# A change to a kernel

A Trainium2 kernel in raw Bass. Each change is traced through the code before it is run; then its result is given, and at the end why.

## The inputs

From the reference program:

~~~python
kernel_name = 'mk_adj_resnorm_d1_adj_r2_ecdd06'
_drawn_inputs = setup_inputs
def setup_inputs(seed: int=0):
    np.random.seed(seed)
    _w = jnp.asarray
    def _rec_inputs():
        import jax
        import jax.numpy as jnp
        _gk = jax.random.key(seed)
        x = 7.22e-05 + 1 * jax.random.normal(jax.random.fold_in(_gk, 1), (4096, 512), jnp.float32)
        _w = (1.0 + jnp.arange(4096, dtype=jnp.float32)) ** (-0.5)
        _w = _w / _w.mean()
        _pij = jnp.clip(0.000488281 * _w[:, None] * _w[None, :], 0.0, 1.0)
        _a = jax.random.uniform(jax.random.fold_in(_gk, 2), (4096, 4096)) < _pij
        _af = _a.astype(jnp.float32)
        adj = _af
        return (x, adj)
    x, adj = _rec_inputs()
    def _L0_gnn_setup():
        import jax, jax.numpy as jnp
        import numpy as np
        N = 4096
        D = 512
        key = jax.random.key(seed)
        ks = jax.random.split(key, 13)
        w_scale = 1.0 / np.sqrt(D)
        inp = {'query': jax.random.normal(ks[0], (N, D), dtype=jnp.float32), 'key': jax.random.normal(ks[1], (N, D), dtype=jnp.float32), 'value': jax.random.normal(ks[2], (N, D), dtype=jnp.float32), 'adj_matrix': jax.random.randint(ks[3], (N, N), 0, 2).astype(jnp.float32), 'Wq': jax.random.normal(ks[4], (D, D), dtype=jnp.float32) * w_scale, 'bq': jax.random.normal(ks[5], (D,), dtype=jnp.float32) * 0.01, 'Wk': jax.random.normal(ks[6], (D, D), dtype=jnp.float32) * w_scale, 'bk': jax.random.normal(ks[7], (D,), dtype=jnp.float32) * 0.01, 'Wv': jax.random.normal(ks[8], (D, D), dtype=jnp.float32) * w_scale, 'bv': jax.random.normal(ks[9], (D,), dtype=jnp.float32) * 0.01, 'Wm': jax.random.normal(ks[10], (D, D), dtype=jnp.float32) * w_scale, 'bm': jax.random.normal(ks[11], (D,), dtype=jnp.float32) * 0.01}
        return inp
    _L0_gnn_all = _L0_gnn_setup()
    _L0_gnn_in = {k: v for k, v in _L0_gnn_all.items() if k in ('key', 'value', 'Wq', 'bq', 'Wk', 'bk', 'Wv', 'bv', 'Wm', 'bm')}
    del _L0_gnn_all
    return {'x': x, 'adj': adj, 'L0_gnn_key': _L0_gnn_in['key'], 'L0_gnn_value': _L0_gnn_in['value'], 'L0_gnn_Wq': _L0_gnn_in['Wq'], 'L0_gnn_bq': _L0_gnn_in['bq'], 'L0_gnn_Wk': _L0_gnn_in['Wk'], 'L0_gnn_bk': _L0_gnn_in['bk'], 'L0_gnn_Wv': _L0_gnn_in['Wv'], 'L0_gnn_bv': _L0_gnn_in['bv'], 'L0_gnn_Wm': _L0_gnn_in['Wm'], 'L0_gnn_bm': _L0_gnn_in['bm']}
def setup_inputs(seed=0):
    import zlib
    import numpy as np
    out = dict(_drawn_inputs(seed))
    spreads = {}
    factors = {'L0_gnn_bq': 61.364, 'L0_gnn_bk': 64.0, 'L0_gnn_bv': 6.99, 'L0_gnn_bm': 6.509}
    for name, (base, spread) in spreads.items():
        noise = np.random.default_rng([zlib.crc32(name.encode()), seed]).standard_normal(out[name].shape)
        drawn = base * np.exp(spread * noise) if base else spread * noise
        out[name] = jnp.asarray(drawn.astype(out[name].dtype))
    for name, factor in factors.items():
        out[name] = (out[name] * factor).astype(out[name].dtype)
    return out
~~~

## The kernel

This version passes the check below. Parts that the changes do not touch are left out, as marked.

~~~python
from contextlib import ExitStack, contextmanager
import concourse.bass as bass
from concourse import mybir
F32 = mybir.dt.float32
BF16 = mybir.dt.bfloat16
I32 = mybir.dt.int32
ALU = mybir.AluOpType
ACT = mybir.ActivationFunctionType
AX_X = mybir.AxisListType.X
P = 128
N = 4096
D = 512
DC = D // P
T = N // P
HT = T // 2
G8 = P // HT
GK = N // G8
CH = 3
SLOTS = CH * P
GS = SLOTS // G8
SPC = P // G8
MAXR = -(-GK // GS)
NB = N // 512
HALVES = 2 * T
KV = 3
INV_SCALE = 1.0 / float(N) ** 0.5
MASKED = -1e9
TINY = 1e-5
C_ID = 0
C_DESC = C_ID + P
C_GRP = C_DESC + GK
C_SEL = C_GRP + P
C_BK = C_SEL + HT
C_BA = C_BK + 1
C_THR = C_BA + T
C_NEG = C_THR + MAXR - 1
C_EPS = C_NEG + 1
C_CUT = C_EPS + 1
C_B = C_CUT + T
C_ALL = C_B + 3 * DC
@contextmanager
def strided(eng, start, stop, step):
    with eng.Fori(0, (stop - start) // step) as m:
        yield m * step + start
def build(nc, adj_tiles, adj_cols, kv_rows, value, x, xT, wq, wk, wv, wmT, bm, consts, out):
    with ExitStack() as ctx:
        def sb(name, shape, dt=F32):
            return ctx.enter_context(nc.sbuf_tensor(name, shape, dt))
        def sem(name):
            return ctx.enter_context(nc.semaphore(name))
        bank = [ctx.enter_context(nc.psum_tensor(f"bank{i}", [P, 512], F32)) for i in range(8)]
        cst = sb("cst", [P, C_ALL])
        ident = cst[:, C_ID:C_ID + P]
        descending = cst[:, C_DESC:C_DESC + GK]
        group_mask = cst[:, C_GRP:C_GRP + P].rearrange("p (g s) -> p g s", g=G8)
        cut_select = cst[0:3 * T, C_CUT:C_CUT + T]
        tile_select = cst[:, C_SEL:C_SEL + HT]
        qT = sb("qT", [P, DC, N])
        G = sb("G", [P, DC, D])
        beta = sb("beta", [P, D])
        vsum = sb("vsum", [P, D])
        ones = sb("ones", [P, P])
        left = sb("left", [P, 2, GK])
        c_cols = sb("c_cols", [P, T])
        c_cuts = sb("c_cuts", [P, 3, T])
        c_cut = sb("c_cut", [P, T], BF16)
        c_rows = sb("c_rows", [3 * T, P], BF16)
        ones_bf = sb("ones_bf", [3 * T, P], BF16)
        slots = sb("slots", [P, 2, GS])
        index = sb("index", [P, T, 2 * CH], I32)
        neg_max = sb("neg_max", [P, T])
# ... lines 72 to 74 left out
        O = sb("O", [P, T, D])
# ... lines 76 to 81 left out
        kv = sb("kv", [P, KV, CH, 2 * D])
# ... lines 83 to 87 left out
        beta_row = kv_flat[0:1, 4096:4096 + D]
        bm_row = kv_flat[0:1, 4608:4608 + D]
        adj_g = sb("adj_g", [P, KV, CH, P])
        keyT = sb("keyT", [P, CH, D])
        v_acc = keyT[:, 0:2, :].rearrange("p c d -> p (c d)")
        c_part = keyT[:, 2, :]
        work = sb("work", [P, 2064])
        prodT = work[:, 0:2 * SLOTS].rearrange("p (b s) -> p b s", b=2)
        probT = work[:, 2 * SLOTS:4 * SLOTS].rearrange("p (b s) -> p b s", b=2)
        score = work[:, 4 * SLOTS:5 * SLOTS]
        M = work[:, 0:DC * D].rearrange("p (a d) -> p a d", a=DC)
        u_col = work[:, 2048:2052]
        w_col = work[:, 2052:2056]
        kappa = work[:, 2056:2057]
        c_tile = sb("c_tile", [P, 2, P], BF16)
        one_hot = c_tile[:, :, :].rearrange("p b r -> p (b r)")
        index_now = sb("index_now", [P, KV, 2 * CH], I32)
        chunk_max = sb("chunk_max", [P, 2])
        new_max = sb("new_max", [P, 2])
        alpha = sb("alpha", [P, 2])
        p_rest = sb("p_rest", [P, 2])
        p_sum = sb("p_sum", [P, 2])
        l_add = sb("l_add", [P, 2])
        spread = sb("spread", [P, CH, G8, SPC])
        x_buf = [kv_flat[:, i * 512:(i + 1) * 512] for i in range(4)]
        on_buf = [kv_flat[:, 3072 + i * 512:3072 + (i + 1) * 512] for i in range(2)]
        onT_buf = [kv_flat[:, 4096 + i * 512:4096 + (i + 1) * 512].rearrange("p (a r) -> p a r", a=DC)
# ... lines 115 to 128 left out
        filled = sem("filled")
# ... lines 130 to 141 left out
        c_sb = sem("c_sb")
        left_sb = sem("left_sb")
        lead_sb = sem("lead_sb")
        lead_ps = sem("lead_ps")
        kv_zeroed = sem("kv_zeroed")
        rounds_ready = sem("rounds_ready")
        took = sem("took")
        cuts_sb = sem("cuts_sb")
        spread_sb = sem("spread_sb")
        spread_ps = sem("spread_ps")
        index_ready = sem("index_ready")
        index_copied = sem("index_copied")
        gathered = [sem(f"gathered{i}") for i in range(KV)]
        keyT_ps = sem("keyT_ps")
        keyT_sb = sem("keyT_sb")
        c_ready = sem("c_ready")
        score_ps = sem("score_ps")
        prodT_sb = sem("prodT_sb")
        prod_ps = sem("prod_ps")
        abs_sb = sem("abs_sb")
        tiny_sb = sem("tiny_sb")
        masked = sem("masked")
# ... lines 164 to 173 left out
        pv_ps = sem("pv_ps")
# ... lines 175 to 189 left out
        rstd_sb = sem("rstd_sb")
        fin_sb = sem("fin_sb")
        stored = [sem(f"stored{i}") for i in range(2)]
        FILLS = 5
        TAKES = 4 * GS // 8
        x_tiles = x.rearrange("(r t) d -> t r d", t=T)
        out_tiles = out.rearrange("(r t) d -> t r d", t=T)
        v_rows = value.rearrange("(b p k) d -> b p (k d)", p=P, k=2)
        def one(ap, i):
            return ap[bass.ds(i, 1)].rearrange("a p n -> p (a n)")
        def cols(ap, start, n):
            return ap[:, bass.ds(start, n)]
        def wait_apart(eng, s, value):
            eng.wait_ge(s, value)
            eng.sem_inc(passed, 1)
        def tile_steps(eng, step):
            step(0, 0, 0, True, False, False)
            step(1, 0, 1, True, True, False)
            with eng.Fori(0, (T - 2) // 6) as m:
                for j in range(6):
                    step(m * 6 + (2 + j), m * 2 + (2 + j) // KV, 2 + j, True, True, True)
            step(T, T // KV, T % 6, False, True, True)
            step(T + 1, (T + 1) // KV, (T + 1) % 6, False, False, True)
        @contextmanager
        def more_rounds(eng):
            eng.wait_ge(rounds_ready, 1)
            n = eng.value_load(rounds_i[0:1, 0:1], min_val=0, max_val=MAXR - 1)
            with eng.If(n > 0):
                with eng.Fori(0, n) as m:
                    yield m + 1
        IN_BUF = [len(range(b, T, KV)) for b in range(KV)]
# ... lines 221 to 227 left out
            def load_values(b, i):
                sp.wait_ge(v_added, b + 1)
                sp.dma_start(v_buf[i], one(v_rows, b)).then_inc(v_in[i], 16)
            def load_xT(nb, j):
                sp.wait_ge(c_ps, nb + 1)
                sp.dma_start(xT_buf[j], xT[bass.ds(nb, 1)].rearrange("a p d n -> p (a d) n")
                             ).then_inc(xT_in[j], 16)
# ... lines 235 to 254 left out
            def store(t, s):
                sp.wait_ge(fin_sb, t + 1)
                sp.dma_start(one(out_tiles, t), fin_buf[s % 2]).then_inc(stored[s % 2], 16)
# ... lines 258 to 266 left out
        def _(pool):
            nc.gpsimd.memset(v_acc, 0.0).then_inc(v_added, 2)
            def add_values(start, stop):
                with strided(pool, start, stop, 2) as b:
                    for j in range(2):
                        pool.wait_ge(v_in[j], b * 8 + 16)
                        pool.wait_ge(v_added, b + (j + 2))
                        nc.gpsimd.tensor_tensor(v_acc, v_acc, v_buf[j], ALU.add).then_inc(v_added, 1)
            add_values(0, 6)
            pool.wait_ge(prep_ps, 2 * DC + 5)
            pool.wait_ge(prep_sb, 2 * DC + 5)
            nc.gpsimd.memset(kv_flat, 0.0).then_inc(kv_zeroed, 1)
            add_values(6, 2 * NB)
            pool.wait_ge(kv_zeroed, 1)
            def gather(r, t, b, wait):
                n = r * T + t
                if wait:
                    wait_apart(pool, prodT_sb, n - (KV - 1))
                nc.gpsimd.tensor_copy(index_now[:, b, :], index[:, bass.ds(t, 1), :].rearrange("p a c -> p (a c)")
                                      ).then_inc(index_copied, 1)
                wait_apart(pool, index_copied, n + 1)
                for c in range(CH):
                    pool.indirect_dma_start(
                        adj_g[:, b, c, :], None, adj_cols,
                        bass.IndirectOffsetOnAxis(index_now[:, b, CH + c:CH + c + 1], 0),
                    ).then_inc(gathered[b], 16)
                if wait:
                    wait_apart(pool, pv_ps, n - (KV - 1))
                for c in range(CH):
                    pool.indirect_dma_start(
                        kv[:, b, c, :], None, kv_rows,
                        bass.IndirectOffsetOnAxis(index_now[:, b, c:c + 1], 0),
                        bounds_check=N - 1, oob_is_err=False,
                    ).then_inc(gathered[b], 16)
            def gather_round(r):
                wait_apart(pool, index_ready, r * (4 * CH) + 2 * CH)
                for t in range(KV + 2):
                    gather(r, t, t % KV, t >= KV)
# ... lines 305 to 307 left out
                for t in range(HT - 2, HT + 1):
                    if t == HT:
                        wait_apart(pool, index_ready, r * (4 * CH) + 4 * CH)
                    gather(r, t, t % KV, True)
                with strided(pool, HT + 1, T, KV) as t:
# ... lines 313 to 323 left out
        def _(pe):
# ... lines 325 to 358 left out
            def project(nb, j, a):
                if a == 0:
                    pe.wait_ge(xT_in[j], nb * 8 + (16 - 8 * j))
                pe.wait_ge(q_sb, nb * DC + (a + 1))
                for d in range(DC):
                    mm = nc.tensor.matmul(bank[2 + a % 2][:, :], M[:, d, a * P:(a + 1) * P],
                                          xT_buf[j][:, d, :], start=(d == 0), stop=(d == DC - 1))
                mm.then_inc(q_ps, 1)
            def project_c(nb, j):
                pe.wait_ge(c_part_sb, nb * DC + DC)
                pe.wait_ge(c_sb, nb + 1)
                for k in range(4):
                    mm = nc.tensor.matmul(bank[4 + j][:, k:k + 1], c_part[:, k * P:(k + 1) * P], ones[:, 0:1],
                                          start=True, stop=True)
                mm.then_inc(c_ps, 1)
# ... lines 374 to 392 left out
            def block_step(nb, j, h):
                for a in range(DC):
                    project(nb - 1, 1 - j, a)
                    scan(nb, h, 2 * a)
                    scan(nb, h, 2 * a + 1)
                project_c(nb - 1, 1 - j)
# ... lines 399 to 403 left out
            def spread_slots(r, h):
                for c in range(CH):
                    pe.wait_ge(spread_sb, r * (2 * CH) + (h * CH + c + 1))
                    nc.tensor.matmul(bank[6 + h][:, c * HT:(c + 1) * HT],
                                     spread[:, c, :, :].rearrange("p g s -> p (g s)"), tile_select,
                                     start=True, stop=True).then_inc(spread_ps, 1)
# ... lines 410 to 413 left out
            project_c(NB - 1, 1)
            pe.wait_ge(v_added, 2 + 2 * NB)
            pe.wait_ge(lead_sb, 5)
            for k in range(2):
                mm = nc.tensor.matmul(bank[0][:, :], ones[:, :], v_acc[:, k * D:(k + 1) * D],
                                      start=(k == 0), stop=(k == 1))
            mm.then_inc(lead_ps, 1)
            nc.tensor.matmul(bank[1][0:1, 0:P], small[:, 42:43], ident, start=True, stop=True).then_inc(lead_ps, 1)
            pe.wait_ge(q_sb, NB * DC + 2)
            pe.wait_ge(c_sb, NB + 2)
            pe.wait_ge(cuts_sb, 6)
            nc.tensor.transpose(bank[2][0:3 * T, 0:P], c_cuts[:, :, :].rearrange("p c t -> p (c t)"), ident
                                ).then_inc(lead_ps, 1)
            spread_slots(0, 1)
            def attend(r):
                wait_apart(pe, index_ready, r * (4 * CH) + 4 * CH)
                def step(t, third, s, new, mid, old):
                    n, p = r * T + t, s % 2
                    def keys(c):
                        if not (s < 1 and c < 2):
                            pe.wait_ge(keyT_sb, n * CH + (c - 1))
                        ps = bank[4 + (s * CH + c) % 2]
                        for a in range(DC):
                            mm = nc.tensor.transpose(ps[:, a * P:(a + 1) * P], kv[:, s % KV, c, a * P:(a + 1) * P],
                                                     ident)
                        mm.then_inc(keyT_ps, 1)
                    def scores(c):
                        pe.wait_ge(keyT_sb, n * CH + (c + 1))
                        ps = bank[6 + p][:, c * P:(c + 1) * P]
                        for a in range(DC):
                            mm = nc.tensor.matmul(ps, keyT[:, c, a * P:(a + 1) * P], cols(qT[:, a, :], t * P, P),
                                                  start=False, stop=(a == DC - 1), skip_group_check=True)
                        return mm
                    def values(c):
                        return nc.tensor.matmul(bank[2 + p][:, :], probT[:, p, c * P:(c + 1) * P],
                                                kv[:, (s - 2) % KV, c, D:2 * D], start=(c == 0), stop=(c == CH - 1))
                    if old:
                        pe.wait_ge(probT_sb, n - 1)
                        if s >= 4:
                            pe.wait_ge(o_sb, n - 3)
                        for c in range(CH - 1):
                            values(c)
                    if mid:
                        pe.wait_ge(prodT_sb, n)
                        if s >= 2:
                            pe.wait_ge(masked, n - 1)
                        for c in range(CH):
                            mm = nc.tensor.transpose(bank[0][:, c * P:(c + 1) * P],
                                                     prodT[:, 1 - p, c * P:(c + 1) * P], ident)
                        mm.then_inc(prod_ps, 1)
                    if old:
                        values(CH - 1).then_inc(pv_ps, 1)
                    if new:
                        pe.wait_ge(gathered[s % KV], (r * IN_BUF[s % KV] + (third + 1)) * (32 * CH))
                        keys(0)
                        keys(1)
                    if new:
                        pe.wait_ge(c_ready, n + 1)
                        if s >= 2:
                            pe.wait_ge(prodT_sb, n - 1)
                        nc.tensor.matmul(bank[6 + p][:, 0:SLOTS], ones_bf[:, :],
                                         c_tile[0:3 * T, p, :].unsqueeze(1).broadcast_to([3 * T, CH, P]),
                                         start=True, stop=False, skip_group_check=True)
                        scores(0)
                        keys(2)
                        scores(1)
                    if mid:
                        pe.wait_ge(weight_sb, n)
                        if s >= 2:
                            pe.wait_ge(probT_sb, n - 1)
                        for c in range(CH):
                            mm = nc.tensor.transpose(bank[1][:, c * P:(c + 1) * P], score[:, c * P:(c + 1) * P], ident)
                        mm.then_inc(probT_ps, 1)
                    if new:
                        scores(2).then_inc(score_ps, 1)
                tile_steps(pe, step)
            attend(0)
            with more_rounds(pe) as r:
                spread_slots(r, 0)
                spread_slots(r, 1)
                attend(r)
            def out_step(t, s, new, old):
                if new:
                    pe.wait_ge(on_sb, t + 1)
                    if s >= 2:
                        pe.wait_ge(onT_sb, t - 1)
                    for a in range(DC):
                        mm = nc.tensor.transpose(bank[4 + s % 2][:, a * P:(a + 1) * P],
                                                 on_buf[s % 2][:, a * P:(a + 1) * P], ident)
                    mm.then_inc(onT_ps, 1)
                if old:
                    pe.wait_ge(onT_sb, t)
                    if s >= 3:
                        pe.wait_ge(y_sb, t - 2)
                    for a in range(DC):
                        mm = nc.tensor.matmul(bank[6 + s % 2][:, :], onT_buf[(s - 1) % 2][:, a, :], G[:, a, :],
                                              start=(a == 0), stop=(a == DC - 1))
                    mm.then_inc(y_ps, 1)
            for t in range(4):
                out_step(t, t, True, t >= 1)
# ... lines 514 to 518 left out
        def _(act):
            act.sem_inc(q_sb, 2)
            act.sem_inc(c_sb, 2)
            act.wait_ge(prep_sb, DC + 3)
            with strided(act, 0, NB, 2) as nb:
                for j in range(2):
                    for a in range(DC):
                        act.wait_ge(q_ps, nb * DC + (DC * j + a + 1))
                        nc.scalar.activation(cols(qT[:, a, :], nb * 512 + 512 * j, 512), bank[2 + a % 2][:, :],
                                             ACT.Identity, bias=u_col[:, a:a + 1]).then_inc(q_sb, 1)
                    act.wait_ge(c_ps, nb + (j + 3))
                    nc.scalar.activation(cols(c_cols, nb * 4 + 4 * j, 4), bank[4 + j][:, 0:4],
                                         ACT.Identity, bias=kappa).then_inc(c_sb, 1)
            def attend(r, first):
                def size_of_scores(n):
                    act.wait_ge(prod_ps, n)
                    nc.scalar.activation(score, bank[0][:, 0:SLOTS], ACT.Abs).then_inc(abs_sb, 1)
                def step(t, third, s, new, mid, old):
                    n, p = r * T + t, s % 2
                    def copy_keys(c):
                        act.wait_ge(keyT_ps, n * CH + (c + 1))
                        if s >= 1:
                            act.wait_ge(score_ps, n)
                        nc.scalar.activation(keyT[:, c, :], bank[4 + (s * CH + c) % 2][:, :], ACT.Copy
                                             ).then_inc(keyT_sb, 1)
                    if mid:
                        size_of_scores(n)
                    if new:
                        copy_keys(0)
                        copy_keys(1)
                    if mid:
                        q = 1 - p
                        act.wait_ge(new_max_sb, n)
                        if not first:
                            nc.scalar.activation(alpha[:, q:q + 1], cols(neg_max, t - 1, 1), ACT.Exp,
                                                 bias=new_max[:, q:q + 1], scale=-1.0).then_inc(alpha_sb, 1)
                        nc.scalar.activation(p_rest[:, q:q + 1], cst[:, C_NEG:C_NEG + 1], ACT.Exp,
                                             bias=new_max[:, q:q + 1]).then_inc(exp_sb, 1)
                        nc.scalar.activation(score, score, ACT.Exp, bias=new_max[:, q:q + 1],
                                             accum_out=p_sum[:, q:q + 1]).then_inc(exp_sb, 1)
                    if new:
                        copy_keys(2)
                    if mid:
                        act.wait_ge(probT_ps, n)
                        if s >= 3:
                            act.wait_ge(pv_ps, n - 2)
                        nc.scalar.activation(probT[:, q, :], bank[1][:, 0:SLOTS], ACT.Copy).then_inc(probT_sb, 1)
                tile_steps(act, step)
            attend(0, True)
            with more_rounds(act) as r:
                attend(r, False)
            act.wait_ge(rest_sb, 1)
            nc.scalar.activation(p_all, neg_max[:, :], ACT.Exp, bias=cst[:, C_NEG:C_NEG + 1]).then_inc(end_exp, 1)
            def out_step(t, s, new, old):
                if new:
                    act.wait_ge(onT_ps, t + 1)
                    if s >= 2:
                        act.wait_ge(y_ps, t - 1)
                    nc.scalar.activation(onT_buf[s % 2].rearrange("p a r -> p (a r)"), bank[4 + s % 2][:, :], ACT.Copy
                                         ).then_inc(onT_sb, 1)
                if old:
                    act.wait_ge(mean_sb, t - 1)
                    nc.scalar.activation(std[:, s % 2:s % 2 + 1], mean_var[:, s % 2, 1:2], ACT.Sqrt,
                                         bias=cst[:, C_EPS:C_EPS + 1]).then_inc(std_sb, 1)
            for t in range(4):
                out_step(t, t, True, t >= 2)
# ... lines 585 to 590 left out
        def _(dve):
            dve.sem_inc(joined_sb, 4)
            dve.sem_inc(stored[0], 16)
            dve.sem_inc(stored[1], 16)
            nc.vector.memset(ones[:, :], 1.0).then_inc(filled, 1)
            nc.vector.memset(ones_bf[:, :], 1.0).then_inc(filled, 1)
            nc.vector.memset(one_hot, 0.0).then_inc(filled, 1)
            dve.wait_ge(filled, 3)
            nc.vector.memset(one_hot[:, 127:128], 1.0).then_inc(filled, 1)
            dve.wait_ge(cst_in, 16)
            nc.vector.tensor_tensor(small[:, 0:DC], cst[:, C_B:C_B + DC], cst[:, C_B + DC:C_B + 2 * DC], ALU.mult
                                    ).then_inc(filled, 1)
            def join(k, i):
                dve.wait_ge(adj_in[i], (k - i) * 4 + 16)
                dve.wait_ge(joined_used, k + 1)
                nc.vector.tensor_scalar(joined[i % 2], adj_buf[i], 0.0, None, ALU.not_equal
                                        ).then_inc(joined_sb, 1)
            def project_c(nb, j):
                dve.wait_ge(xT_in[j], nb * 8 + (16 - 8 * j))
                dve.wait_ge(prep_sb, DC + 3)
                dve.wait_ge(c_ps, nb + 2)
                for d in range(DC):
                    if d == 0:
                        nc.vector.tensor_scalar(c_part, xT_buf[j][:, d, :], w_col[:, d:d + 1], None, ALU.mult
                                                ).then_inc(c_part_sb, 1)
                    else:
                        dve.wait_ge(c_part_sb, nb * DC + d)
                        nc.vector.scalar_tensor_tensor(c_part, xT_buf[j][:, d, :], w_col[:, d:d + 1], c_part,
                                                       ALU.mult, ALU.add).then_inc(c_part_sb, 1)
            def join_block(nb, j):
                for i in range(8):
                    join(nb * 8 + i, i % 4)
                    if i == 4:
                        project_c(nb - 1, 1 - j)
# ... lines 625 to 651 left out
            def number_joined(h):
                dve.wait_ge(joined_used, (h + 1) * (HALVES // 2) + 2)
                nc.vector.scalar_tensor_tensor(left[:, h, :], bank[h][:, :], 0.0, descending, ALU.is_gt, ALU.mult
                                               ).then_inc(lead_sb, 1)
                dve.wait_ge(lead_sb, 2 * h + 1)
                nc.vector.tensor_scalar(bank[h][:, :], left[:, h, :], 0.0, 0.0, ALU.is_gt, ALU.add,
                                        accum_out=small[:, 40 + h:41 + h]).then_inc(lead_sb, 1)
                dve.wait_ge(lead_sb, 2 * h + 2)
            def take(r, h):
                for i in range(0, GS, 8):
                    k = h * (TAKES // 2) + i // 4
                    if k:
                        wait_apart(dve, took, r * TAKES + k)
                    nc.vector.max(slots[:, h, i:i + 8], left[:, h, :]).then_inc(took, 1)
                    wait_apart(dve, took, r * TAKES + (k + 1))
                    nc.vector.match_replace(left[:, h, :], slots[:, h, i:i + 8], left[:, h, :], 0.0
                                            ).then_inc(took, 1)
                for c in range(CH):
                    nc.vector.tensor_tensor(spread[:, c, :, :], group_mask,
                                            slots[:, h, c * SPC:(c + 1) * SPC].unsqueeze(1)
                                            .broadcast_to([P, G8, SPC]), ALU.mult).then_inc(spread_sb, 1)
            def index_slots(r, h):
                dve.wait_ge(spread_ps, r * (2 * CH) + (h + 1) * CH)
                tiles = slice(h * HT, (h + 1) * HT)
                for c in range(CH):
                    v = bank[6 + h][:, c * HT:(c + 1) * HT]
                    nc.vector.tensor_scalar(index[:, tiles, c], v, -float(G8), cst[:, C_BK:C_BK + 1],
                                            ALU.mult, ALU.add).then_inc(index_ready, 1)
                    nc.vector.scalar_tensor_tensor(index[:, tiles, CH + c], v, -float(G8 * T),
                                                   cst[:, C_BA + h * HT:C_BA + (h + 1) * HT],
                                                   ALU.mult, ALU.add).then_inc(index_ready, 1)
            for nb in range(2, NB // 2):
                join_block(nb, nb % 2)
# ... lines 685 to 691 left out
            number_joined(1)
            nc.vector.tensor_tensor(small[:, 42:43], small[:, 40:41], small[:, 41:42], ALU.max).then_inc(lead_sb, 1)
            take(0, 1)
            dve.wait_ge(c_sb, NB + 2)
            for k in range(2):
                rest = c_cuts[:, 2, :] if k else c_cols[:, :]
                if k:
                    dve.wait_ge(cuts_sb, 3)
                nc.vector.tensor_copy(c_cut[:, :], rest).then_inc(cuts_sb, 1)
                dve.wait_ge(cuts_sb, 3 * k + 1)
                nc.vector.tensor_copy(c_cuts[:, k, :], c_cut[:, :]).then_inc(cuts_sb, 1)
                dve.wait_ge(cuts_sb, 3 * k + 2)
                nc.vector.tensor_tensor(c_cuts[:, 2, :], rest, c_cuts[:, k, :], ALU.subtract).then_inc(cuts_sb, 1)
            dve.wait_ge(lead_ps, 1)
            nc.vector.tensor_copy(vsum[:, :], bank[0][:, :]).then_inc(lead_sb, 1)
            dve.wait_ge(lead_ps, 2)
            nc.vector.tensor_reduce(small[0:1, 43:44], bank[1][0:1, 0:P], AX_X, ALU.max).then_inc(lead_sb, 1)
            dve.wait_ge(lead_ps, 3)
            nc.vector.tensor_copy(c_rows[:, :], bank[2][0:3 * T, 0:P]).then_inc(lead_sb, 1)
            index_slots(0, 1)
            dve.wait_ge(lead_sb, 8)
            nc.vector.tensor_scalar(small[0:1, 44:44 + MAXR - 1], cst[0:1, C_THR:C_THR + MAXR - 1], small[0:1, 43:44],
                                    0.0, ALU.is_lt, ALU.add, accum_out=small[0:1, 60:61]).then_inc(lead_sb, 1)
            dve.wait_ge(lead_sb, 9)
            nc.vector.tensor_copy(rounds_i[:, :], small[0:1, 60:61]).then_inc(rounds_ready, 1)
            def attend(r, first):
                def step(t, third, s, new, mid, old):
                    n, p = r * T + t, s % 2
                    if new:
                        nc.vector.tensor_scalar(c_tile[0:3 * T, p, :], c_rows[:, :], cols(cut_select, t, 1), None,
                                                ALU.mult).then_inc(c_ready, 1)
                    if mid:
                        q = 1 - p
                        dve.wait_ge(prod_ps, n)
                        prod = bank[0][:, 0:SLOTS]
                        dve.wait_ge(abs_sb, n)
                        nc.vector.tensor_scalar(score, score, TINY, MASKED, ALU.is_lt, ALU.mult
                                                ).then_inc(tiny_sb, 1)
                        dve.wait_ge(tiny_sb, n)
                        nc.vector.tensor_tensor(score, score, prod, ALU.add).then_inc(masked, 1)
                        dve.wait_ge(masked, n)
                        nc.vector.tensor_reduce(chunk_max[:, q:q + 1], score, AX_X, ALU.max, negate=True
                                                ).then_inc(max_sb, 1)
                        dve.wait_ge(max_sb, n)
                        if first:
                            nc.vector.tensor_scalar(new_max[:, q:q + 1], chunk_max[:, q:q + 1], -MASKED, None,
                                                    ALU.min).then_inc(new_max_sb, 1)
                        else:
                            nc.vector.tensor_tensor(new_max[:, q:q + 1], chunk_max[:, q:q + 1],
                                                    cols(neg_max, t - 1, 1), ALU.min).then_inc(new_max_sb, 1)
                    if old:
                        dve.wait_ge(pv_ps, n - 1)
                        acc = O[:, bass.ds(t - 2, 1), :].rearrange("p a d -> p (a d)")
                        if first:
                            nc.vector.tensor_copy(acc, bank[2 + p][:, :]).then_inc(o_sb, 1)
                        else:
                            nc.vector.scalar_tensor_tensor(acc, acc, alpha[:, p:p + 1], bank[2 + p][:, :],
                                                           ALU.mult, ALU.add).then_inc(o_sb, 1)
                    if mid:
                        dve.wait_ge(exp_sb, n * 2)
                        nc.vector.tensor_scalar(score, score, p_rest[:, q:q + 1], None, ALU.subtract
                                                ).then_inc(weight_sb, 1)
                        l = cols(denom, t - 1, 1)
                        nc.vector.scalar_tensor_tensor(l if first else l_add[:, q:q + 1], p_rest[:, q:q + 1],
                                                       -float(SLOTS), p_sum[:, q:q + 1], ALU.mult, ALU.add
                                                       ).then_inc(denom_sb if first else sum_sb, 1)
                        if not first:
                            dve.wait_ge(alpha_sb, n - T)
                            dve.wait_ge(sum_sb, n - T)
                            nc.vector.scalar_tensor_tensor(l, l, alpha[:, q:q + 1], l_add[:, q:q + 1],
                                                           ALU.mult, ALU.add).then_inc(denom_sb, 1)
                        nc.vector.tensor_copy(cols(neg_max, t - 1, 1), new_max[:, q:q + 1]).then_inc(state_sb, 1)
                    if new:
                        dve.wait_ge(score_ps, n + 1)
                        nc.vector.tensor_tensor(prodT[:, p, :], bank[6 + p][:, 0:SLOTS],
                                                adj_g[:, s % KV, :, :].rearrange("p c r -> p (c r)"), ALU.mult
                                                ).then_inc(prodT_sb, 1)
                tile_steps(dve, step)
                dve.wait_ge(o_sb, r * T + T)
                dve.wait_ge(denom_sb, r * T + T)
                dve.wait_ge(state_sb, r * T + T)
# ... lines 773 to 785 left out
            dve.wait_ge(end_l, 2)
            def out_step(t, s, new, mid, old):
                if new:
                    if s >= 2:
# ... lines 790 to 820 left out
def layout(adj, key, value, x, Wq, Wk, Wv, Wm, bq, bk, bv, bm):
    import numpy as np
    a = adj.reshape(P, T, GK, 2, G8 // 2)
    const = np.zeros((P, C_ALL), np.float32)
# ... lines 825 to 831 left out
    const[:, C_THR:C_THR + MAXR - 1] = [GS * q for q in range(1, MAXR)]
    const[:, C_NEG] = MASKED
    const[:, C_EPS] = 1e-5
    const[:3 * T, C_CUT:C_CUT + T] = np.tile(np.eye(T), (3, 1))
    for i, b in enumerate((bq, bk, bv)):
        const[:, C_B + i * DC:C_B + (i + 1) * DC] = b.reshape(DC, P).T
    return {
# ... lines 839 to 849 left out
def kernel(x, adj, L0_gnn_key, L0_gnn_value, L0_gnn_Wq, L0_gnn_bq, L0_gnn_Wk, L0_gnn_bk, L0_gnn_Wv, L0_gnn_bv,
# ... lines 851 to 858 left out
    args = {n: nc.dram_tensor(n, a.shape, mybir.dt.from_np(a.dtype), kind="ExternalInput").ap()
            for n, a in arrays.items()}
    out = nc.dram_tensor("out", (N, D), F32, kind="ExternalOutput").ap()
# ... lines 862 to 865 left out
~~~

## The check

Each version is built for the chip and then run in the instruction-level simulator with its race detector on. The run must end, and the outputs must be finite and agree with the reference within bounds. A version can fail by a data race, a semaphore race, a deadlock, NaN or inf, wrong values, a read of memory that it has not written, or a refusal by the build. The simulator fills memory that was never written with NaN and refuses most reads of bytes that still belong to an earlier tile.

## Change 1, to the kernel above

~~~diff
--- before.py
+++ after.py
@@ -35,8 +35,7 @@
 C_THR = C_BA + T
 C_NEG = C_THR + MAXR - 1
 C_EPS = C_NEG + 1
-C_CUT = C_EPS + 1
-C_B = C_CUT + T
+C_B = C_EPS + 1
 C_ALL = C_B + 3 * DC
 @contextmanager
 def strided(eng, start, stop, step):
@@ -53,7 +52,6 @@
         ident = cst[:, C_ID:C_ID + P]
         descending = cst[:, C_DESC:C_DESC + GK]
         group_mask = cst[:, C_GRP:C_GRP + P].rearrange("p (g s) -> p g s", g=G8)
-        cut_select = cst[0:3 * T, C_CUT:C_CUT + T]
         tile_select = cst[:, C_SEL:C_SEL + HT]
         qT = sb("qT", [P, DC, N])
         G = sb("G", [P, DC, D])
@@ -62,10 +60,6 @@
         ones = sb("ones", [P, P])
         left = sb("left", [P, 2, GK])
         c_cols = sb("c_cols", [P, T])
-        c_cuts = sb("c_cuts", [P, 3, T])
-        c_cut = sb("c_cut", [P, T], BF16)
-        c_rows = sb("c_rows", [3 * T, P], BF16)
-        ones_bf = sb("ones_bf", [3 * T, P], BF16)
         slots = sb("slots", [P, 2, GS])
         index = sb("index", [P, T, 2 * CH], I32)
         neg_max = sb("neg_max", [P, T])
@@ -88,19 +82,22 @@
         beta_row = kv_flat[0:1, 4096:4096 + D]
         bm_row = kv_flat[0:1, 4608:4608 + D]
         adj_g = sb("adj_g", [P, KV, CH, P])
-        keyT = sb("keyT", [P, CH, D])
-        v_acc = keyT[:, 0:2, :].rearrange("p c d -> p (c d)")
-        c_part = keyT[:, 2, :]
+        keyT = sb("keyT", [P, DC, SLOTS])
+        keyT_flat = keyT[:, :, :].rearrange("p a s -> p (a s)")
+        v_acc = keyT_flat[:, 0:2 * D]
+        c_part = keyT_flat[:, 2 * D:3 * D]
         work = sb("work", [P, 2064])
-        prodT = work[:, 0:2 * SLOTS].rearrange("p (b s) -> p b s", b=2)
-        probT = work[:, 2 * SLOTS:4 * SLOTS].rearrange("p (b s) -> p b s", b=2)
-        score = work[:, 4 * SLOTS:5 * SLOTS]
+        probT = work[:, 0:2 * SLOTS].rearrange("p (b s) -> p b s", b=2)
+        score = work[:, 2 * SLOTS:3 * SLOTS]
+        size = work[:, 3 * SLOTS:4 * SLOTS]
+        q_tile = work[:, 4 * SLOTS:4 * SLOTS + D].rearrange("p (a r) -> p a r", a=DC)
         M = work[:, 0:DC * D].rearrange("p (a d) -> p a d", a=DC)
         u_col = work[:, 2048:2052]
         w_col = work[:, 2052:2056]
         kappa = work[:, 2056:2057]
-        c_tile = sb("c_tile", [P, 2, P], BF16)
-        one_hot = c_tile[:, :, :].rearrange("p b r -> p (b r)")
+        adjT = sb("adjT", [P, SLOTS])
+        spread = adjT[:, :].rearrange("p (c g s) -> p c g s", c=CH, g=G8)
+        one_hot = sb("one_hot", [P, 2 * P], BF16)[:, :]
         index_now = sb("index_now", [P, KV, 2 * CH], I32)
         chunk_max = sb("chunk_max", [P, 2])
         new_max = sb("new_max", [P, 2])
@@ -108,7 +105,6 @@
         p_rest = sb("p_rest", [P, 2])
         p_sum = sb("p_sum", [P, 2])
         l_add = sb("l_add", [P, 2])
-        spread = sb("spread", [P, CH, G8, SPC])
         x_buf = [kv_flat[:, i * 512:(i + 1) * 512] for i in range(4)]
         on_buf = [kv_flat[:, 3072 + i * 512:3072 + (i + 1) * 512] for i in range(2)]
         onT_buf = [kv_flat[:, 4096 + i * 512:4096 + (i + 1) * 512].rearrange("p (a r) -> p a r", a=DC)
@@ -146,18 +142,19 @@
         kv_zeroed = sem("kv_zeroed")
         rounds_ready = sem("rounds_ready")
         took = sem("took")
-        cuts_sb = sem("cuts_sb")
         spread_sb = sem("spread_sb")
         spread_ps = sem("spread_ps")
         index_ready = sem("index_ready")
         index_copied = sem("index_copied")
+        adj_gathered = [sem(f"adj_gathered{i}") for i in range(KV)]
         gathered = [sem(f"gathered{i}") for i in range(KV)]
+        adjT_ps = sem("adjT_ps")
+        adjT_sb = sem("adjT_sb")
+        q_tile_sb = sem("q_tile_sb")
         keyT_ps = sem("keyT_ps")
         keyT_sb = sem("keyT_sb")
-        c_ready = sem("c_ready")
         score_ps = sem("score_ps")
-        prodT_sb = sem("prodT_sb")
-        prod_ps = sem("prod_ps")
+        prod_sb = sem("prod_sb")
         abs_sb = sem("abs_sb")
         tiny_sb = sem("tiny_sb")
         masked = sem("masked")
@@ -190,7 +187,7 @@
         rstd_sb = sem("rstd_sb")
         fin_sb = sem("fin_sb")
         stored = [sem(f"stored{i}") for i in range(2)]
-        FILLS = 5
+        FILLS = 4
         TAKES = 4 * GS // 8
         x_tiles = x.rearrange("(r t) d -> t r d", t=T)
         out_tiles = out.rearrange("(r t) d -> t r d", t=T)
@@ -281,7 +278,7 @@
             def gather(r, t, b, wait):
                 n = r * T + t
                 if wait:
-                    wait_apart(pool, prodT_sb, n - (KV - 1))
+                    wait_apart(pool, adjT_ps, n - (KV - 1))
                 nc.gpsimd.tensor_copy(index_now[:, b, :], index[:, bass.ds(t, 1), :].rearrange("p a c -> p (a c)")
                                       ).then_inc(index_copied, 1)
                 wait_apart(pool, index_copied, n + 1)
@@ -289,7 +286,7 @@
                     pool.indirect_dma_start(
                         adj_g[:, b, c, :], None, adj_cols,
                         bass.IndirectOffsetOnAxis(index_now[:, b, CH + c:CH + c + 1], 0),
-                    ).then_inc(gathered[b], 16)
+                    ).then_inc(adj_gathered[b], 16)
                 if wait:
                     wait_apart(pool, pv_ps, n - (KV - 1))
                 for c in range(CH):
@@ -421,9 +418,6 @@
             nc.tensor.matmul(bank[1][0:1, 0:P], small[:, 42:43], ident, start=True, stop=True).then_inc(lead_ps, 1)
             pe.wait_ge(q_sb, NB * DC + 2)
             pe.wait_ge(c_sb, NB + 2)
-            pe.wait_ge(cuts_sb, 6)
-            nc.tensor.transpose(bank[2][0:3 * T, 0:P], c_cuts[:, :, :].rearrange("p c t -> p (c t)"), ident
-                                ).then_inc(lead_ps, 1)
             spread_slots(0, 1)
             def attend(r):
                 wait_apart(pe, index_ready, r * (4 * CH) + 4 * CH)
@@ -437,46 +431,33 @@
                             mm = nc.tensor.transpose(ps[:, a * P:(a + 1) * P], kv[:, s % KV, c, a * P:(a + 1) * P],
                                                      ident)
                         mm.then_inc(keyT_ps, 1)
-                    def scores(c):
-                        pe.wait_ge(keyT_sb, n * CH + (c + 1))
-                        ps = bank[6 + p][:, c * P:(c + 1) * P]
+                    def scores(c, stop):
+                        pe.wait_ge(keyT_sb, n * CH + stop)
                         for a in range(DC):
-                            mm = nc.tensor.matmul(ps, keyT[:, c, a * P:(a + 1) * P], cols(qT[:, a, :], t * P, P),
-                                                  start=False, stop=(a == DC - 1), skip_group_check=True)
+                            mm = nc.tensor.matmul(bank[6 + p][:, c * P:stop * P], q_tile[:, a, :],
+                                                  keyT[:, a, c * P:stop * P], start=(a == 0), stop=(a == DC - 1))
                         return mm
-                    def values(c):
-                        return nc.tensor.matmul(bank[2 + p][:, :], probT[:, p, c * P:(c + 1) * P],
-                                                kv[:, (s - 2) % KV, c, D:2 * D], start=(c == 0), stop=(c == CH - 1))
                     if old:
                         pe.wait_ge(probT_sb, n - 1)
                         if s >= 4:
                             pe.wait_ge(o_sb, n - 3)
-                        for c in range(CH - 1):
-                            values(c)
-                    if mid:
-                        pe.wait_ge(prodT_sb, n)
-                        if s >= 2:
-                            pe.wait_ge(masked, n - 1)
                         for c in range(CH):
-                            mm = nc.tensor.transpose(bank[0][:, c * P:(c + 1) * P],
-                                                     prodT[:, 1 - p, c * P:(c + 1) * P], ident)
-                        mm.then_inc(prod_ps, 1)
-                    if old:
-                        values(CH - 1).then_inc(pv_ps, 1)
+                            mm = nc.tensor.matmul(bank[2 + p][:, :], probT[:, p, c * P:(c + 1) * P],
+                                                  kv[:, (s - 2) % KV, c, D:2 * D], start=(c == 0), stop=(c == CH - 1))
+                        mm.then_inc(pv_ps, 1)
                     if new:
-                        pe.wait_ge(gathered[s % KV], (r * IN_BUF[s % KV] + (third + 1)) * (32 * CH))
-                        keys(0)
-                        keys(1)
-                    if new:
-                        pe.wait_ge(c_ready, n + 1)
-                        if s >= 2:
-                            pe.wait_ge(prodT_sb, n - 1)
-                        nc.tensor.matmul(bank[6 + p][:, 0:SLOTS], ones_bf[:, :],
-                                         c_tile[0:3 * T, p, :].unsqueeze(1).broadcast_to([3 * T, CH, P]),
-                                         start=True, stop=False, skip_group_check=True)
-                        scores(0)
-                        keys(2)
-                        scores(1)
+                        items = r * IN_BUF[s % KV] + (third + 1)
+                        pe.wait_ge(adj_gathered[s % KV], items * (16 * CH))
+                        if s >= 1:
+                            pe.wait_ge(adjT_sb, n)
+                        for c in range(CH):
+                            mm = nc.tensor.transpose(bank[0][:, c * P:(c + 1) * P], adj_g[:, s % KV, c, :], ident)
+                        mm.then_inc(adjT_ps, 1)
+                        pe.wait_ge(gathered[s % KV], items * (16 * CH))
+                        for c in range(CH):
+                            keys(c)
+                        pe.wait_ge(q_tile_sb, n + 1)
+                        scores(0, CH - 1)
                     if mid:
                         pe.wait_ge(weight_sb, n)
                         if s >= 2:
@@ -485,7 +466,7 @@
                             mm = nc.tensor.transpose(bank[1][:, c * P:(c + 1) * P], score[:, c * P:(c + 1) * P], ident)
                         mm.then_inc(probT_ps, 1)
                     if new:
-                        scores(2).then_inc(score_ps, 1)
+                        scores(CH - 1, CH).then_inc(score_ps, 1)
                 tile_steps(pe, step)
             attend(0)
             with more_rounds(pe) as r:
@@ -530,22 +511,15 @@
                     nc.scalar.activation(cols(c_cols, nb * 4 + 4 * j, 4), bank[4 + j][:, 0:4],
                                          ACT.Identity, bias=kappa).then_inc(c_sb, 1)
             def attend(r, first):
-                def size_of_scores(n):
-                    act.wait_ge(prod_ps, n)
-                    nc.scalar.activation(score, bank[0][:, 0:SLOTS], ACT.Abs).then_inc(abs_sb, 1)
                 def step(t, third, s, new, mid, old):
                     n, p = r * T + t, s % 2
-                    def copy_keys(c):
-                        act.wait_ge(keyT_ps, n * CH + (c + 1))
+                    if mid:
+                        act.wait_ge(prod_sb, n)
+                        nc.scalar.activation(size, score, ACT.Abs).then_inc(abs_sb, 1)
+                    if new:
                         if s >= 1:
                             act.wait_ge(score_ps, n)
-                        nc.scalar.activation(keyT[:, c, :], bank[4 + (s * CH + c) % 2][:, :], ACT.Copy
-                                             ).then_inc(keyT_sb, 1)
-                    if mid:
-                        size_of_scores(n)
-                    if new:
-                        copy_keys(0)
-                        copy_keys(1)
+                        nc.scalar.activation(q_tile, qT[:, :, bass.ds(t * P, P)], ACT.Copy).then_inc(q_tile_sb, 1)
                     if mid:
                         q = 1 - p
                         act.wait_ge(new_max_sb, n)
@@ -557,7 +531,11 @@
                         nc.scalar.activation(score, score, ACT.Exp, bias=new_max[:, q:q + 1],
                                              accum_out=p_sum[:, q:q + 1]).then_inc(exp_sb, 1)
                     if new:
-                        copy_keys(2)
+                        for c in range(CH):
+                            act.wait_ge(keyT_ps, n * CH + (c + 1))
+                            nc.scalar.activation(keyT[:, :, c * P:(c + 1) * P],
+                                                 bank[4 + (s * CH + c) % 2][:, :].rearrange("p (a k) -> p a k", a=DC),
+                                                 ACT.Copy).then_inc(keyT_sb, 1)
                     if mid:
                         act.wait_ge(probT_ps, n)
                         if s >= 3:
@@ -593,9 +571,8 @@
             dve.sem_inc(stored[0], 16)
             dve.sem_inc(stored[1], 16)
             nc.vector.memset(ones[:, :], 1.0).then_inc(filled, 1)
-            nc.vector.memset(ones_bf[:, :], 1.0).then_inc(filled, 1)
             nc.vector.memset(one_hot, 0.0).then_inc(filled, 1)
-            dve.wait_ge(filled, 3)
+            dve.wait_ge(filled, 2)
             nc.vector.memset(one_hot[:, 127:128], 1.0).then_inc(filled, 1)
             dve.wait_ge(cst_in, 16)
             nc.vector.tensor_tensor(small[:, 0:DC], cst[:, C_B:C_B + DC], cst[:, C_B + DC:C_B + 2 * DC], ALU.mult
@@ -692,43 +669,30 @@
             number_joined(1)
             nc.vector.tensor_tensor(small[:, 42:43], small[:, 40:41], small[:, 41:42], ALU.max).then_inc(lead_sb, 1)
             take(0, 1)
-            dve.wait_ge(c_sb, NB + 2)
-            for k in range(2):
-                rest = c_cuts[:, 2, :] if k else c_cols[:, :]
-                if k:
-                    dve.wait_ge(cuts_sb, 3)
-                nc.vector.tensor_copy(c_cut[:, :], rest).then_inc(cuts_sb, 1)
-                dve.wait_ge(cuts_sb, 3 * k + 1)
-                nc.vector.tensor_copy(c_cuts[:, k, :], c_cut[:, :]).then_inc(cuts_sb, 1)
-                dve.wait_ge(cuts_sb, 3 * k + 2)
-                nc.vector.tensor_tensor(c_cuts[:, 2, :], rest, c_cuts[:, k, :], ALU.subtract).then_inc(cuts_sb, 1)
             dve.wait_ge(lead_ps, 1)
             nc.vector.tensor_copy(vsum[:, :], bank[0][:, :]).then_inc(lead_sb, 1)
             dve.wait_ge(lead_ps, 2)
             nc.vector.tensor_reduce(small[0:1, 43:44], bank[1][0:1, 0:P], AX_X, ALU.max).then_inc(lead_sb, 1)
-            dve.wait_ge(lead_ps, 3)
-            nc.vector.tensor_copy(c_rows[:, :], bank[2][0:3 * T, 0:P]).then_inc(lead_sb, 1)
             index_slots(0, 1)
-            dve.wait_ge(lead_sb, 8)
+            dve.wait_ge(lead_sb, 7)
             nc.vector.tensor_scalar(small[0:1, 44:44 + MAXR - 1], cst[0:1, C_THR:C_THR + MAXR - 1], small[0:1, 43:44],
                                     0.0, ALU.is_lt, ALU.add, accum_out=small[0:1, 60:61]).then_inc(lead_sb, 1)
-            dve.wait_ge(lead_sb, 9)
+            dve.wait_ge(lead_sb, 8)
             nc.vector.tensor_copy(rounds_i[:, :], small[0:1, 60:61]).then_inc(rounds_ready, 1)
+            dve.wait_ge(c_sb, NB + 2)
             def attend(r, first):
                 def step(t, third, s, new, mid, old):
                     n, p = r * T + t, s % 2
-                    if new:
-                        nc.vector.tensor_scalar(c_tile[0:3 * T, p, :], c_rows[:, :], cols(cut_select, t, 1), None,
-                                                ALU.mult).then_inc(c_ready, 1)
                     if mid:
                         q = 1 - p
-                        dve.wait_ge(prod_ps, n)
-                        prod = bank[0][:, 0:SLOTS]
+                        dve.wait_ge(score_ps, n)
+                        dve.wait_ge(adjT_sb, n)
+                        nc.vector.scalar_tensor_tensor(score, bank[6 + q][:, 0:SLOTS], cols(c_cols, t - 1, 1),
+                                                       adjT[:, :], ALU.add, ALU.mult).then_inc(prod_sb, 1)
                         dve.wait_ge(abs_sb, n)
-                        nc.vector.tensor_scalar(score, score, TINY, MASKED, ALU.is_lt, ALU.mult
-                                                ).then_inc(tiny_sb, 1)
+                        nc.vector.tensor_scalar(size, size, TINY, MASKED, ALU.is_lt, ALU.mult).then_inc(tiny_sb, 1)
                         dve.wait_ge(tiny_sb, n)
-                        nc.vector.tensor_tensor(score, score, prod, ALU.add).then_inc(masked, 1)
+                        nc.vector.tensor_tensor(score, score, size, ALU.add).then_inc(masked, 1)
                         dve.wait_ge(masked, n)
                         nc.vector.tensor_reduce(chunk_max[:, q:q + 1], score, AX_X, ALU.max, negate=True
                                                 ).then_inc(max_sb, 1)
@@ -739,6 +703,11 @@
                         else:
                             nc.vector.tensor_tensor(new_max[:, q:q + 1], chunk_max[:, q:q + 1],
                                                     cols(neg_max, t - 1, 1), ALU.min).then_inc(new_max_sb, 1)
+                    if new:
+                        dve.wait_ge(adjT_ps, n + 1)
+                        if s >= 1:
+                            dve.wait_ge(prod_sb, n)
+                        nc.vector.tensor_copy(adjT[:, :], bank[0][:, 0:SLOTS]).then_inc(adjT_sb, 1)
                     if old:
                         dve.wait_ge(pv_ps, n - 1)
                         acc = O[:, bass.ds(t - 2, 1), :].rearrange("p a d -> p (a d)")
@@ -761,11 +730,6 @@
                             nc.vector.scalar_tensor_tensor(l, l, alpha[:, q:q + 1], l_add[:, q:q + 1],
                                                            ALU.mult, ALU.add).then_inc(denom_sb, 1)
                         nc.vector.tensor_copy(cols(neg_max, t - 1, 1), new_max[:, q:q + 1]).then_inc(state_sb, 1)
-                    if new:
-                        dve.wait_ge(score_ps, n + 1)
-                        nc.vector.tensor_tensor(prodT[:, p, :], bank[6 + p][:, 0:SLOTS],
-                                                adj_g[:, s % KV, :, :].rearrange("p c r -> p (c r)"), ALU.mult
-                                                ).then_inc(prodT_sb, 1)
                 tile_steps(dve, step)
                 dve.wait_ge(o_sb, r * T + T)
                 dve.wait_ge(denom_sb, r * T + T)
@@ -832,7 +796,6 @@
     const[:, C_THR:C_THR + MAXR - 1] = [GS * q for q in range(1, MAXR)]
     const[:, C_NEG] = MASKED
     const[:, C_EPS] = 1e-5
-    const[:3 * T, C_CUT:C_CUT + T] = np.tile(np.eye(T), (3, 1))
     for i, b in enumerate((bq, bk, bv)):
         const[:, C_B + i * DC:C_B + (i + 1) * DC] = b.reshape(DC, P).T
     return {
~~~

### Trace

1. Hunks in order:
- Constants: `C_CUT` removed, so `C_B = C_EPS + 1`; `cut_select` goes.
- SBUF: `c_cuts`, `c_cut`, `c_rows`, `ones_bf`, `prodT`, `c_tile` go. `keyT` becomes `[P, DC, SLOTS]`. `v_acc` and `c_part` are views of it. `work` now holds `probT`, `score`, `size`, `q_tile`. `adjT` is new and `spread` is a view of it. `one_hot` is its own tensor.
- Semaphores: out `cuts_sb`, `c_ready`, `prodT_sb`, `prod_ps`; in `adj_gathered[3]`, `adjT_ps`, `adjT_sb`, `q_tile_sb`, `prod_sb`. `FILLS` is 4.
- Pool: adjacency gathers wait on `adjT_ps` and signal `adj_gathered[b]`.
- PE: the cuts transpose goes; adjacency goes through bank 0; scores are `q_tile` against `keyT`; values form one group.
- ACT: Abs writes `size`, `q_tile` is copied, and all three key copies follow Exp.
- DVE: fills, lead counts, the product from bank 6/7, and the `adjT` copy change.
- Layout: the cut selector goes.

2. Sizes. SLOTS=384, DC=4, so `keyT` is 1536 columns; `v_acc` is 0..1023 and `c_part` 1024..1535. In `work`: probT 0..767, score 768..1151, size 1152..1535, q_tile 1536..2047; `u_col` starts at 2048, untouched. `spread` needs 3·8·16 = 384, equal to `adjT`. SBUF shrinks; three more semaphores is small.

3. Fill and lead counts. `filled`: ones 1, one_hot 2, column 127 is 3, small 4 = FILLS. The wait for 2 covers both memsets. `lead_sb`: number_joined gives 4, the max 5, vsum 6, reduce 7; `wait_ge(lead_sb, 7)` then 8 match. `lead_ps` ends at 2, and its printed waits ask for 1 and 2.

4. Layout of values. `transpose(ps[:, a*P...], kv[:, s % KV, c, ...])` gives dimension by slot. ACT stores it as `keyT[:, :, c*P:(c+1)*P]` from `p (a k)`. With `q_tile[:, a, :]` stationary, bank 6+p holds query rows by slots. Adding `cols(c_cols, t - 1, 1)` per row equals the old term, since `c_cols` comes from `c_part[:, k*P...]` with queries on partitions. `adj_g` is slot by query; its transpose matches. Padding slots still multiply by an adjacency value and meet the same TINY test.

5. PSUM groups. `scores(0, 2)` starts and finishes columns 0..255; `scores(2, 3)` starts columns 256..383. The Trainium skill's PSUM page says a starting matmul clears flags over the whole bank but not data. The first group is complete, so nothing is lost. Bank 2+p has one group of three.

6. Is `qT` read on ACT before its own writes land? Step 0 has no wait. It reads columns 0..127, written in block 0. Before `project(7, 3)` PE waits `q_sb` for 32, two of them preset, so 30 activations are complete, and ACT waited `q_ps` 32. Only block 7's last two writes stay open, on columns 3584 upward. From step 1, `wait_ge(score_ps, n)` follows PE's wait for `NB * DC + 2`. Closed. The same `q_ps` 32 proves M is no longer read where `q_tile` lands.

7. First write of bank 0. PE's transpose at t=0 skips `adjT_sb`. DVE's `vsum` read precedes `index_slots(0, 1)`, whose twelfth `index_ready` PE awaits. The later increment comes from DVE, a strict FIFO engine; DVE's unchanged read of `p_rest`, which ACT overwrites after `new_max_sb`, rests on the same order.

8. `adjT` and `spread`. At t=0 DVE copies after `wait_ge(spread_ps, ...)` in index_slots, so PE has read spread. At t≥1 `wait_ge(prod_sb, n)` guards the previous product read. The product waits `adjT_sb, n`. At t=T there is no copy and the product uses count T from step T-1.

9. Score banks. At t=2 PE rewrites bank 6, last holding item 0. It waits `adjT_sb` 2, whose copy in DVE step 1 waited `prod_sb` 1, the read of item 0. For t=8 the counts are 8 and 7. At T there is no new score.

10. `score` and `size`. DVE at t overwrites `score` after `score_ps` n; on PE that follows step t-1's `probT` transposes, so the old score has been read. DVE adds only after `abs_sb` n, which implies `prod_sb` n, covering its own read after write. `tiny_sb` and `masked` cover the rest. ACT overwrites `size` after `prod_sb` n, behind the previous masked add.

11. `q_tile` and `keyT`: ACT waits `score_ps` n before both. At s=0 of a later round, step T's `new_max_sb` already implies the last score. First key writes wait `keyT_ps` 1, behind PE's reads of `v_acc` and `c_part`.

12. Deadlock. In step t, PE's third key transpose waits `keyT_sb` 3n+1, ACT's first copy, after Exp. Exp needs `new_max_sb` n, which needs score and adjT from step t-1 only. `weight_sb` n needs `pv_ps` n-1, the top of PE's step, and `adjT_ps` n+1, before the keys. Pool for item n needs `pv_ps` n-2, from PE step n-1. No cycle. Step 0 has only new work; step T+1 only values.

13. Gather semaphores. Item counts are 48 per visit on each of two semaphores. The next adjacency gather into b waits `adjT_ps`, behind PE's wait on `adj_gathered[b]`; the value gather waits `pv_ps`. No shared-count race.

14. Does the earlier Pool wait still protect `index_now[:, b, :]`? At n=3 the copy waits `adjT_ps` 1. PE raises this after `adj_gathered[0]` but before waiting `gathered[0]`. So value gathers of item 0 are not proven complete; formerly `prodT_sb` 1 proved it. `adj_g` itself is safe. The offsets are consumed where descriptors are made: the DMA page says GpSimd's Q7 cores generate them. The copy is a later Pool instruction, so whether it conflicts depends on whether offset reads count at generation or until data lands. Q7 cores are not mutually ordered, and the Trainium skill does not say when offsets are released, so this stays open.

15. Operands: the product takes one PSUM tensor, one SBUF tensor and a pointer scalar, all at partition 0; GpSimd touches no PSUM. The left-out parts of gather_round, layout and out_step decide nothing found here.

16. Weighing: counts, banks, values and waits agree. The riskiest new access is the `index_now` overwrite of step 14, which rests on Pool issue where the value gathers are not proven complete, with a data race as the alternative. Among the others, bank 6/7 reuse is closed by `pe.wait_ge(adjT_sb, n)`. A pass is the likelier forecast.

Verdict before the run: it passes the check (chance of passing: 63 in 100).

### Result

The version failed with a data race.

~~~text
RaceCondition: Single-core race (core 0)
WRITE(index_now) without proper synchronization with prior op READ(index_now) that updates gathered0 to 16, but this WRITE only waited on gathered0 >= 0.
Prior Instruction I-450 :  PL DMACopy out=[dt.float32@kv_set:[[9216, 128], [1, 1024]]] in=[dt.float32@kv_rows_set:[[1024, 4096], [1, 1024]], dt.int32@index_now_set:[[18, 128], [1, 1]], R[Pool_val_4095_448]] queue=qPoolDynamic mode=Copy oob_is_err=False cce_op=AluOpType.bypass single_packet=False ant_dge_precooked=False  update:S[gathered0]+=16
Current Instruction I-501 :  PL TensorCopy out=[dt.int32@index_now_set:[[18, 128], [1, 6]]] in=[dt.int32@index_set+18:[[192, 128], [1, 6]]]  update:S[index_copied]++1
~~~

## Trying a fix

Step 14 found it: I-450, a value gather counted by `gathered0`, reads the `index_now` row that I-501 overwrites. `adjT_ps` cannot prove it landed; `keyT_ps` can, because PE raises that count for the item after waiting for both gathers, and earlier than `pv_ps`.

~~~diff
--- before.py
+++ after.py
@@ -279,5 +279,5 @@
                 n = r * T + t
                 if wait:
-                    wait_apart(pool, adjT_ps, n - (KV - 1))
+                    wait_apart(pool, keyT_ps, n * CH - (KV - 1) * CH)
                 nc.gpsimd.tensor_copy(index_now[:, b, :], index[:, bass.ds(t, 1), :].rearrange("p a c -> p (a c)")
                                       ).then_inc(index_copied, 1)
~~~

The count 3(n-2) completes the key transposes of item n-3. PE issues them after waiting `gathered` and after its adjacency transposes, so `index_now` and `adj_g` are both free. They need ACT's copies, which need only items already gathered, and `pv_ps` n-2 comes later anyway, so no cycle appears. The count of `passed` is unchanged. The main risk is a fault elsewhere in the change that this stop hid. Chance of passing: 82 in 100.

The patched version passed the check.

The pass confirms that `keyT_ps` supplies the missing order in this check; the patched version was not run on a chip. The patch cures the fault. The full 3n - 6 is more than the offsets need: 3n - 8, the first key transposes of item n-3, already implies its value gathers. At the fourth item of a round it gives up the overlap of that item's adjacency gathers with those value gathers; separate offset tiles for the two groups could keep it.

## Why change 1 failed

The rule that the check applies, as the message shows it, is that an indirect DMA reads its offsets until its own semaphore arrives; Pool issue order does not release them. Before the change, `prodT_sb` rose only after scores whose keys PE had read behind the one `gathered[b]` wait, which counted both groups.

Chip harm is unclear. By the Trainium skill's DMA page, Q7 cores compute the descriptors, and `wait_apart(pool, index_copied, n + 1)` for items 1 and 2 makes all cores finish later copies, so harm looks unlikely. When the offsets are released stays open.

The trace in hindsight. Step 14 found the exact place. It left open whether the offset reads count at descriptor generation or until the data lands, and step 16 turned the open point into a forecast of a pass, assuming that Pool issue order would satisfy the checker. Its statement that the waits agree is false under the check's rule: the wait before the copy does not cover the value gathers.

The printed code gave a hint against that. The kernel waits on `index_copied` between a Pool copy and the gathers on the same queue, so it does not rely on Pool order in that direction. The `pv_ps` wait, which would imply that the value gathers are complete, stands after the copy in `gather`.

Step 13 is right about counts, but it examined only `adj_g` and `kv` as destinations, not the offset operand. The counts recomputed in steps 3, 9 and 12 hold.

To carry over. When one completion semaphore over several indirect DMAs is split in two, recheck each buffer those DMAs read, offset tiles included: the wait before its rewrite must imply completion of every DMA that reads it, in whichever group it is counted.
